# A change to a kernel

A Trainium2 kernel in raw Bass for eight cores. Each change is traced through the code before it is run; then its result is given, and at the end why.

## The inputs

From the reference program:

~~~python
kernel_name = 'mk_seq_postln_d1_jaxref_r4_e8eba2'
~~~

The reference program's inputs, by name, type and shape, before any split over the cores:

~~~text
L0_attn_x: float32 [1, 4096, 512]
L0_attn_Wq: float32 [512, 512]
L0_attn_Wk: float32 [512, 512]
L0_attn_Wv: float32 [512, 512]
L0_attn_Wg: float32 [512, 512]
L0_attn_Wp: float32 [512, 512]
L0_ffn_W_up: float32 [2048, 512]
L0_ffn_W_gate: float32 [2048, 512]
L0_ffn_W_down: float32 [512, 2048]
~~~

## The kernel

This version passes the check below. Parts that the changes do not touch are left out, as marked.

~~~python
from contextlib import ExitStack
import numpy as np
import concourse.bass as bass
import concourse.mybir as mybir
from concourse.alu_op_type import AluOpType as ALU
ACT = mybir.ActivationFunctionType
AX = mybir.AxisListType
F32 = mybir.dt.float32
F32R = mybir.dt.float32r
F16 = mybir.dt.float16
F8 = mybir.dt.float8e4
P = 128
CORES = 8
TOKENS, D, E = 4096, 512, 2048
KT = D // P
ET = E // P
OWN = TOKENS // CORES
TT = OWN // P
PREFIX = (TOKENS - OWN) // P
BLOCK_OF_CORE = (7, 5, 2, 0, 6, 4, 3, 1)
FIRST = 4
PAIRS = (PREFIX - FIRST) // 2
# ... lines 23 to 26 left out
PIECE = 1024
MATS = 3
PER_MAT = D * E // (P * PIECE)
PIECES = MATS * PER_MAT
RESIDENT = 4
SPARE = 4
# ... lines 33 to 35 left out
XO, WQ, WG, WP = 0, 2, 4, 6
# ... lines 37 to 45 left out
UP, GATE = range(2)
# ... lines 47 to 50 left out
FULL = EARLY + PLAIN + OWNED
# ... lines 52 to 56 left out
PAIRED = [use for q in range(1, PAIRS) for use in quarters(q)]
SPLIT = ([("fv", 0), ("fv", 1)] + EARLY[FIRST:] + [("fv", 2), ("fv", 3)] + PLAIN + PAIRED
         + [use for use in OWNED if use[0] != "g"])
ORDER_FULL = {use: n + 1 for n, use in enumerate(FULL)}
# ... lines 61 to 70 left out
K_A, V_B, V_A, K_B = range(4)
def product(q, name):
    return len(PRODUCTS) * (q - 1) + PRODUCTS.index(name) + 1
def quarter(q, which):
    return 4 * (q - 1) + which + 1
def added(q, which):
    return 3 * (q - 1) + (K_A, V_B, K_B).index(which) + 1
def snapshot(q, name):
    return 3 * (q - 1) + ("P1", "P6", "P5").index(name) + 1
def x_split(q):
    return 1 + 2 * q
def scaled(use):
    return use[0] in ("k", "q", "g")
def parts_of_chunk(c):
    kinds = ("fk", "fv") if c < FIRST else ("pk", "pv")
    return max(ORDER_SPLIT[kind, c] for kind in kinds)
STREAM = RESIDENT + SPARE
CODED_FROM = [STREAM + 1, STREAM + 2]
# ... lines 89 to 99 stand in the diff
CODED_FROM = {0: 3, 1: 8}
def summed(t):
    return SUM_ORDER.index(t) + 1
def coded(t):
    return CODE_ORDER.index(t) + 1
def first_load(t):
    return min(n for n, load in enumerate(LOADS) if load[0] == t)
def last_load(t):
    return max(n for n, load in enumerate(LOADS) if load[0] == t)
def earlier_in_slot(n):
    return [i for i in range(n) if LOADS[i][1] == LOADS[n][1]]
def freed_in(n):
    t = LOADS[n][0]
    uses = SUMS if last_load(t) != n else CODES
    return min((q for q in uses if t in uses[q]), default=PAIRS)
def loads_at(q):
    return [n for n in range(len(LOADS)) if earlier_in_slot(n) and freed_in(earlier_in_slot(n)[-1]) == q]
def build(nc, x_first, x_rows, x_pairs, x_own_t, x_own_rows, w_vk, w_late, w_ffn, out):
    ctx = ExitStack()
    def sem(name):
        return ctx.enter_context(nc.semaphore(name))
    def sb(name, shape, dt, where=ctx):
        return where.enter_context(nc.sbuf_tensor(name, shape, dt))
    def overlay(*lives):
        made = []
        for n, life in enumerate(lives):
            stack = ctx if n == len(lives) - 1 else ExitStack()
            made.append([sb(*buffer, stack) for buffer in life])
            if stack is not ctx:
                stack.close()
        return made
    causal = sb("causal", [P, P], F32)
    ident = sb("ident", [P, P], F32)
    ones = sb("ones", [P, P], F32)
    warm = sb("warm", [P, 1], F32)
    minus_half = sb("minus_half", [P, FIRST], F32)
    minus_one = sb("minus_one", [P, 2], F32)
    norm = sb("norm", [P, PREFIX], F32R)
    rest = sb("rest", [P, PREFIX], F32)
    ident_r = sb("ident_r", [P, P], F32R)
    ssq = sb("ssq", [P, PREFIX], F32)
    rms = sb("rms", [P, PREFIX], F32)
    ssq_own = sb("ssq_own", [P, TT], F32)
    rms_own = sb("rms_own", [P, TT], F32)
    asum = sb("asum", [P, PIECES], F32)
    msum = sb("msum", [P, MATS], F32)
    msum_all = sb("msum_all", [P, MATS], F32)
    scale = sb("scale", [P, MATS], F32)
    thr = sb("thr", [P, MATS], F32)
    nthr = sb("nthr", [P, MATS], F32)
    ffn_scale = sb("ffn_scale", [P, 6], F32)
    stats = sb("stats", [P, TT, 6], F32)
    ln = sb("ln", [P, TT, 2], F32)
    rstd = sb("rstd", [P, TT], F32)
    shift = sb("shift", [P, TT], F32)
    stats2 = sb("stats2", [P, TT + 1, 6], F32)
    ln2 = sb("ln2", [P, TT, 2], F32)
    rstd2 = sb("rstd2", [P, TT], F32)
    (raw_vk, raw_first), (_, stage_e), (codes,) = overlay(
        [("raw_vk", [P, KT, 2, D], F32), ("raw_first", [P, KT, FIRST * P], F32)],
        [("codes_first", [P, PER_MAT, PIECE], F8), ("stage_e", [P, SPARE, PIECE], F32)],
        [("codes", [P, MATS * ET, D], F8)])
# ... lines 162 to 171 stand in the diff
        [("late", [P, LATE_SLOTS, 2, D], F32)])
    (x_raw,), (rows_own,) = overlay(
        [("x_raw", [P, X_SLOTS, 2, KT, P], F32)],
        [("rows_own", [P, TT, D], F32)])
    (_, even_raw), (x_even,), (qT,) = overlay(
# ... lines 177 to 186 stand in the diff
        [("x_odd", [P, 2, 7, HALF], F32R), ("stage_s", [P, PIECE], F32)],
        [("gate_place", [P, KT, OWN], F32), ("stage_c", [P, 2, PIECE], F32)],
        [("gateT", [P, KT, OWN], F32), ("sT", [P, 2, (4 + 3 + 2 + 1) * P], F32R)])
    (u32, y32, yT, silu_u, h32), (kT, v_own), (kv_parts,) = overlay(
        [("u32", [P, TT, D], F32), ("y32", [P, TT, D], F32), ("yT", [P, 2, KT, OWN], F16), ("silu_u", [P, 2, OWN], F32),
         ("h32", [P, OWN], F32)],
# ... lines 193 to 205 stand in the diff
    def combined_raw(q):
        return odd_raw if q % 2 else even_raw
    def slot_of_piece(s):
        if s < RESIDENT:
# ... lines 210 to 216 stand in the diff
            return state[n]
        if kind == "fv":
            return work[n]
        if use in PLAIN:
            return work[PLAIN.index(use)]
        return work[(ORDER_OWN[use] + 3) % 4]
    bank_x, bank_z = work[0], work[2]
    def bank_y(q):
        return work[1] if q % 2 else work[3]
    def norm_bank(q):
        return bank_y(q)
    def slot32(use):
        return t32[:, (ORDER_SPLIT[use] - 1) % T_SLOTS, :]
    def columns(use):
        return OWN - P * use[1] if use[0] == "s" else D
    def parts_of(use, part):
        kind, n = use
        if kind == "k":
            return kT[:, part, n, :]
        if kind == "q":
            return qT[:, part, n, :]
        if kind == "v":
            return v_own[:, n, part, :]
        if kind == "s":
            return score_parts(n, part)
        return kv_parts[:, n % KV_SLOTS, kind in ("fv", "pv"), part, :]
    def score_parts(j, part):
        first = sum(OWN - P * i for i in range(j))
        return sT[:, part, first:first + OWN - P * j]
    warm_ready, ones_ready, consts_ready, fill_done = (sem(n) for n in ("warm_ready", "ones_ready", "consts_ready", "fill_done"))
    first_loaded = [sem(f"first_loaded{k}") for k in range(KT)]
# ... lines 248 to 254 stand in the diff
    product_done, snapshot_taken, quarter_added, quarter_silu = (
        sem(n) for n in ("product_done", "snapshot_taken", "quarter_added", "quarter_silu"))
    late_loaded = [sem(f"late_loaded{s}") for s in range(LATE_SLOTS)]
    rows_own_loaded = sem("rows_own_loaded")
    firsthi_ready, firstlo_ready = sem("firsthi_ready"), sem("firstlo_ready")
    whi_ready, wlo_ready, latehi_ready, latelo_ready = (sem(n) for n in ("whi_ready", "wlo_ready", "latehi_ready", "latelo_ready"))
    ssq_own_ready, ms_own_ready, rms_own_ready, row_spread, rms_row_ready = (
        sem(n) for n in ("ssq_own_ready", "ms_own_ready", "rms_own_ready", "row_spread", "rms_row_ready"))
    bank_full, bank_read, bank_scaled, function_done = (sem(n) for n in ("bank_full", "bank_read", "bank_scaled", "function_done"))
    masked, hi_ready, lo_ready = sem("masked"), sem("hi_ready"), sem("lo_ready")
    ssq_ready, rms_eps_ready, rms_ready = sem("ssq_ready"), sem("rms_eps_ready"), sem("rms_ready")
    xhi_ready, xlo_ready = sem("xhi_ready"), sem("xlo_ready")
    chunk_done, state_done = sem("chunk_done"), sem("state_done")
    abs_done, msum_ready, msum_all_ready, thr_ready = (sem(n) for n in ("abs_done", "msum_ready", "msum_all_ready", "thr_ready"))
    small, scales_ready = sem("small"), sem("scales_ready")
    below_ready, piece_coded = sem("below_ready"), sem("piece_coded")
    kvhi_ready, kvlo_ready = sem("kvhi_ready"), sem("kvlo_ready")
    o_done, gated, oghi_ready, oglo_ready = (sem(n) for n in ("o_done", "gated", "oghi_ready", "oglo_ready"))
    wp_done, u_ready, stats_ready, mean_ready, var_ready, rstd_ready, shift_ready, y_ready = (
        sem(n) for n in ("wp_done", "u_ready", "stats_ready", "mean_ready", "var_ready", "rstd_ready", "shift_ready", "y_ready"))
    yT_done, yThi_ready, yTlo_ready = sem("yT_done"), sem("yThi_ready"), sem("yTlo_ready")
    up_done, gate_done, down_done = sem("up_done"), sem("gate_done"), sem("down_done")
    silu_ready, h_ready, hhi_ready, hlo_ready = (sem(n) for n in ("silu_ready", "h_ready", "hhi_ready", "hlo_ready"))
    z_ready, stats2_ready, mean2_ready, centred, var2_ready, rstd2_ready = (
        sem(n) for n in ("z_ready", "stats2_ready", "mean2_ready", "centred", "var2_ready", "rstd2_ready"))
    out_ready, last_half_ready, out_stored = sem("out_ready"), sem("last_half_ready"), sem("out_stored")
# ... lines 281 to 291 left out
    def wait_piece(engine, n):
        engine.wait_ge(piece_loaded[LOADS[n][1]], 16 * (len(earlier_in_slot(n)) + 1))
# ... lines 294 to 297 left out
    def _(sp):
        def load_rows(n):
            if n >= X_SLOTS:
                sp.wait_ge(ssq_ready, 2 * (n - X_SLOTS) + 2)
            sp.dma_start(rows[:, n % X_SLOTS], x_rows[n]).then_inc(rows_loaded[n % X_SLOTS], 16)
        def load_x(q):
            if q >= X_SLOTS:
                sp.wait_ge(xlo_ready, max(1, 2 * (q - X_SLOTS)))
            sp.dma_start(x_raw[:, q % X_SLOTS], x_pairs[q]).then_inc(x_loaded[q % X_SLOTS], 16)
        def load_piece(n):
            t, slot = LOADS[n]
            if earlier_in_slot(n):
                before = earlier_in_slot(n)[-1]
                old = LOADS[before][0]
                if last_load(old) == before:
                    sp.wait_ge(piece_coded, coded(old))
                else:
                    sp.wait_ge(abs_done, summed(old))
            sp.dma_start(slot_of_piece(slot), w_ffn[t]).then_inc(piece_loaded[slot], 16)
        def load_late(n):
            if n >= LATE_SLOTS:
                sp.wait_ge(latelo_ready, n - LATE_SLOTS + 1)
            src = x_own_t[n - XO] if n < WQ else w_late[n - WQ]
            sp.dma_start(late[:, n % LATE_SLOTS], src).then_inc(late_loaded[n % LATE_SLOTS], 16)
        for k in range(KT):
            sp.dma_start(raw_first[:, k, :], x_first[k]).then_inc(first_loaded[k], 16)
            for n in (V_, K_):
                sp.dma_start(raw_vk[:, k, n, :], w_vk[k, n]).then_inc(vk_loaded[k][n], 16)
# ... lines 326 to 331 left out
        for n in range(RESIDENT):
            load_piece(n)
        sp.wait_ge(firstlo_ready, KT)
        for n in range(RESIDENT, RESIDENT + 2):
            load_piece(n)
# ... lines 337 to 339 left out
        sp.wait_ge(bank_full, len(EARLY))
        load_piece(STREAM)
        sp.wait_ge(traw_ready, 4)
        for n in range(RESIDENT + 2, RESIDENT + 4):
            load_piece(n)
        for q in range(PAIRS):
            if 0 < q and q + 3 < PAIRS:
                load_rows(q + 5)
            if 0 < q and q + 2 < PAIRS:
                load_x(q + 2)
            if q == PAIRS - 2:
                sp.wait_ge(xlo_ready, 2 * (PAIRS - 1))
                sp.dma_start(rows_own[:], x_own_rows).then_inc(rows_own_loaded, 16)
                sp.wait_ge(ssq_ready, PREFIX)
                for n in range(2):
                    load_late(XO + n)
            for n in loads_at(q):
                load_piece(n)
        for n in range(2):
            load_late(WQ + n)
        sp.wait_ge(product_done, product(PAIRS - 1, "P4"))
# ... lines 361 to 366 stand in the diff
            load_piece(n)
        for n in range(2):
            load_late(WP + n)
        for tt in range(TT - 1):
            sp.wait_ge(out_ready, tt + 1)
            sp.dma_start(out[tt], y32[:, tt, :]).then_inc(out_stored, 16)
        for done, half in zip(((out_ready, TT), (last_half_ready, 1)), LAST_PARTS):
            sp.wait_ge(*done)
            sp.dma_start(out[TT - 1][:, half], y32[:, TT - 1, half]).then_inc(out_stored, 16)
        sp.wait_ge(out_stored, 16 * (TT + 1))
    @block.tensor
    def _(pe):
        def passes(dst, lhs, rhs, start, stop):
            for n, (a, b) in enumerate(PARTS):
                mm = pe.matmul(dst, lhs(a), rhs(b), start=start and n == 0, stop=stop and n == 2, skip_group_check=True)
            return mm
        def free_bank(use):
            n = ORDER_OWN[use]
            if n == 0:
                pe.wait_ge(quarter_silu, quarter(PAIRS - 2, V_A))
            elif n == 1:
                pe.wait_ge(quarter_added, added(PAIRS - 1, K_A))
            elif n == 2:
                pe.wait_ge(quarter_silu, quarter(PAIRS - 1, V_A))
            elif n == 3:
                pe.wait_ge(quarter_added, added(PAIRS - 1, K_B))
            else:
                wait_bank_read(pe, OWN_RING[n - 4])
        def early(kind, n, k, parts):
            for t in range(FIRST):
# ... lines 397 to 399 left out
                if k == KT - 1 and parts[-1] == PARTS[-1]:
                    mm.then_inc(bank_full, 1)
        def project(kind, n, c):
# ... lines 403 to 408 left out
            mm.then_inc(bank_full, 1)
        def multiply(q, dst, block, other, start=True):
            for k in range(2):
                mm = passes(dst[:], lambda a: x_parts(q)[:, a, block, k * P:(k + 1) * P], lambda b: other(b, k), start and k == 0, k == 1)
# ... lines 413 to 417 left out
        def of_t(n):
            return lambda b, k: w_t[:, b, n, k, :]
# ... lines 420 to 432 left out
        def add_to_state(c, tiles=range(KT)):
# ... lines 434 to 436 left out
            for t in tiles:
                mm = passes(state[t][:], lambda a: kv_parts[:, c % KV_SLOTS, 0, a, t * P:(t + 1) * P],
                            lambda b: kv_parts[:, c % KV_SLOTS, 1, b, :], c == 0, c == PREFIX - 1)
                if c == PREFIX - 1:
                    mm.then_inc(state_done, 1)
                elif t == KT - 1:
                    mm.then_inc(chunk_done, 1)
        def pair(q):
# ... lines 445 to 450 left out
            else:
                pe.wait_ge(quarter_added, added(q - 1, K_A))
            multiply(q, bank_x, A12, k_rows(2))
            if q + 1 < PAIRS:
# ... lines 455 to 463 left out
            else:
                pe.wait_ge(quarter_added, added(q - 1, K_B))
# ... lines 466 to 472 left out
            pe.wait_ge(quarter_added, added(q, V_B))
# ... lines 474 to 476 left out
        def own_transposed(kind, weight, m, needed=None):
            free_bank((kind, m))
            for k in range(KT):
                if needed is not None and m == 0:
                    pe.wait_ge(latelo_ready, needed + k // 2 + 1)
                mm = passes(bank((kind, m))[:], lambda a: weight[:, a, k, m * P:(m + 1) * P], lambda b: x_own[:, b, k, :],
                            k == 0, k == KT - 1)
            mm.then_inc(bank_full, 1)
        def own_v(t):
            free_bank(("v", t))
            for k in range(KT):
                mm = passes(bank(("v", t))[:], lambda a: x_own[:, a, k, t * P:(t + 1) * P], lambda b: w_kv[:, V_, b, k, :],
                            k == 0, k == KT - 1)
            mm.then_inc(bank_full, 1)
        def scores(j):
            free_bank(("s", j))
            for m in range(KT):
                if j == 0:
                    pe.wait_ge(lo_ready, ORDER_SPLIT["q", m])
                mm = passes(bank(("s", j))[:, 0:OWN - P * j], lambda a: kT[:, a, m, j * P:(j + 1) * P],
                            lambda b: qT[:, b, m, j * P:OWN], m == 0, m == KT - 1)
            mm.then_inc(bank_full, 1)
        def against_state(m):
            for k in range(KT):
                passes(state[m][:], lambda a: kv[:, a, k, m * P:(m + 1) * P], lambda b: qT[:, b, k, :], k == 0, False)
        def own_values(m):
            for j in range(TT):
                if m == 0:
                    pe.wait_ge(lo_ready, ORDER_SPLIT["s", j])
                mm = passes(state[m][:, j * P:OWN], lambda a: v_own[:, j, a, m * P:(m + 1) * P],
# ... lines 507 to 509 left out
        for _ in range(WARM_UP):
            pe.matmul(state[0][:, 0:P], ones[:], ones[:], start=True, stop=True, skip_group_check=True)
# ... lines 512 to 530 left out
        project("pv", V_, b)
        add_to_state(2)
        add_to_state(3)
        for q in range(1, PAIRS):
            pair(q)
        pe.wait_ge(rms_own_ready, 1)
        free_bank(("n", 0))
        for t in range(TT):
            mm = pe.matmul(bank(("n", 0))[:, t * P:(t + 1) * P], rms_own[:, t:t + 1].broadcast_to((P, P)), ident[:], start=t == 0,
                           stop=True, skip_group_check=True)
        mm.then_inc(row_spread, 1)
        pe.wait_ge(latelo_ready, WQ)
        own_transposed("k", w_kv[:, K_], 0)
        add_to_state(PREFIX - 2)
        own_transposed("k", w_kv[:, K_], 1)
        add_to_state(PREFIX - 1)
        for m in range(2, KT):
            own_transposed("k", w_kv[:, K_], m)
# ... lines 549 to 557 stand in the diff
        for m in range(KT):
            against_state(m)
            own_values(m)
        def project_out(tt, k):
            mm = passes(work[tt][:], lambda a: ogT[:, a, k, tt * P:(tt + 1) * P], lambda b: w_out[:, b, k, :],
                        k == 0, k == KT - 1)
            if k == KT - 1:
                mm.then_inc(wp_done, 1)
        def transpose_y(tt):
            pe.wait_ge(y_ready, tt + 1)
            for k in range(KT):
                mm = pe.transpose(work[tt][:, k * P:(k + 1) * P], y32[:, tt, k * P:(k + 1) * P], ident[:])
            mm.then_inc(yT_done, 1)
        pe.wait_ge(latelo_ready, LATE)
        for k in range(KT - 1):
            pe.wait_ge(oglo_ready, k + 1)
            for tt in range(2):
# ... lines 575 to 587 left out
        def expand(t, which, first=0, last=TT - 1):
            dst, done = (state[t % 2], up_done) if which == UP else (state[2 + t % 2], gate_done)
            cols = slice(first * P, (last + 1) * P)
            for k in range(KT):
                for part in range(2):
                    mm = pe.matmul(dst[:, cols], codes[:, which * ET + t, k * P:(k + 1) * P], yT[:, part, k, cols],
# ... lines 594 to 596 left out
        def contract(t, dst, tt, cols=slice(0, D)):
            for part in range(2):
                mm = pe.matmul(dst, hT[:, part, t, tt * P:(tt + 1) * P], codes[:, 2 * ET + t, cols],
# ... lines 600 to 628 left out
                contract(t, work[tt][:], tt)
        for dst, half in zip(LAST_BANKS, LAST_PARTS):
            for t in range(ET):
                contract(t, dst[:, 0:half.stop - half.start], TT - 1, half)
    @block.scalar
    def _(act):
        def split_early(k):
            act.wait_ge(first_loaded[k], 16)
            act.activation(x_early[:, 0, k, :], raw_first[:, k, :], ACT.Copy).then_inc(firsthi_ready, 1)
            for n in (V_, K_):
                act.wait_ge(vk_loaded[k][n], 16)
                act.activation(w_kv[:, n, 0, k, :], raw_vk[:, k, n, :], ACT.Copy).then_inc(whi_ready, 1)
        def split_late(n):
            wait_late(act, n)
            ks = slice(2 * (n % 2), 2 * (n % 2) + 2)
            if n < WQ:
                act.wait_ge(piece_coded, max(coded(t) for t, slot in LOADS if slot < RESIDENT and last_load(t) == LOADS.index((t, slot))))
# ... lines 646 to 652 stand in the diff
            act.activation(dst, late[:, n % LATE_SLOTS], ACT.Copy).then_inc(latehi_ready, 1)
        def function_of(use):
            kind, n = use
            if kind == "g":
                wait_bank_read(act, use)
                act.activation(gateT[:, n, :], gateT[:, n, :], ACT.Tanh, scale=0.5).then_inc(function_done, 1)
                return
            e, cols = ORDER_SPLIT[use], columns(use)
            if scaled(use):
                wait_bank_read(act, use)
                act.activation(slot32(use), slot32(use), ACT.Silu).then_inc(function_done, 1)
                act.wait_ge(function_done, ORDER_COLUMNS[use])
            else:
                act.wait_ge(bank_full, ORDER_FULL[use])
                if e > T_SLOTS:
                    act.wait_ge(lo_ready, e - T_SLOTS)
                if kind == "s":
                    act.activation(slot32(use)[:, 0:cols], bank(use)[:, 0:cols], ACT.Copy).then_inc(bank_read, 1)
                    act.wait_ge(masked, n + 1)
                else:
                    act.wait_ge(*((rms_own_ready, 1) if kind == "v" else (rms_ready, 1 if n < FIRST else 2)))
                    norms = rms_own if kind == "v" else rms
                    act.activation(slot32(use), bank(use)[:], ACT.Silu, scale=norms[:, n:n + 1]).then_inc(bank_read, 1)
                    act.wait_ge(bank_read, ORDER_ROWS[use])
            if kind in ("pk", "pv"):
                act.wait_ge(chunk_done, n - KV_SLOTS + 1)
            elif kind == "k":
                act.wait_ge(chunk_done, PREFIX - 2)
            elif kind == "v":
                act.wait_ge(state_done, KT)
            elif kind == "q":
                act.wait_ge(product_done, product(PAIRS - 1, "P4"))
            elif kind == "s":
                act.wait_ge(piece_coded, PIECES)
            act.activation(parts_of(use, 0), slot32(use)[:, 0:cols], ACT.Copy).then_inc(hi_ready, 1)
        def silu_of(q, which):
# ... lines 689 to 694 left out
            else:
                act.wait_ge(quarter_added, added(q, which))
                src = slot32(use)
            act.activation(slot32(use), src, ACT.Silu, scale=rest[:, use[1]:use[1] + 1]).then_inc(quarter_silu, 1)
        def high_of(q, which):
# ... lines 700 to 702 left out
            act.activation(parts_of(use, 0), slot32(use), ACT.Copy).then_inc(hi_ready, 1)
        def keep(q, name, dst):
            act.wait_ge(product_done, product(q, name))
            if name == "P1" and q > 1:
                act.wait_ge(quarter_added, added(q - 1, V_B))
            elif name == "P6" and q > 1:
                act.wait_ge(quarter_added, added(q - 1, K_B))
            elif name == "P5":
                act.wait_ge(quarter_added, added(q, K_A))
            act.activation(dst[:], bank_y(q)[:], ACT.Copy).then_inc(snapshot_taken, 1)
# ... lines 713 to 717 left out
        def split_plain():
            wait_x(act, 0)
            act.activation(x_even[:, 0, 0:4, :], x_raw[:, 0].rearrange("p c k t -> p (c k t)"), ACT.Copy).then_inc(xhi_ready, 1)
        def wait_x_parts(q):
            if q == 1:
                act.wait_ge(bank_full, len(EARLY))
            elif q == 2:
                act.wait_ge(bank_full, len(EARLY) + len(PLAIN))
            else:
                act.wait_ge(product_done, product(q - 2, "P4"))
        def split_x(q):
            act.wait_ge(x_scaled, q)
            wait_x_parts(q)
            act.activation(x_parts(q)[:, 0, 0:3, :], x_raw[:, q % X_SLOTS].rearrange("p c k t -> p (c k t)")[:, 0:3 * HALF],
                           ACT.Copy).then_inc(xhi_ready, 1)
        def split_combined(q):
            act.wait_ge(combined, 4 * q)
            act.activation(x_parts(q)[:, 0, 3:7, :], combined_raw(q)[:], ACT.Copy).then_inc(xhi_ready, 1)
        def sum_piece(t):
            wait_piece(act, first_load(t))
            act.wait_ge(abs_done, summed(t) - 1)
            if summed(t) == PIECES:
                act.wait_ge(ssq_own_ready, TT)
            act.activation(magnitudes[:], slot_of_piece(LOADS[first_load(t)][1]), ACT.Abs, accum_out=asum[:, t:t + 1]).then_inc(abs_done, 1)
        def square_own(t):
            act.wait_ge(rows_own_loaded, 16)
            act.wait_ge(abs_done, PIECES - 1)
# ... lines 745 to 753 left out
        for use in SPLIT[:2]:
            function_of(use)
        square_x(0)
        for use in SPLIT[2:2 + FIRST]:
            function_of(use)
        square_x(1)
        for use in SPLIT[2 + FIRST:2 * FIRST]:
            function_of(use)
        function_of(PLAIN[0])
        function_of(PLAIN[1])
        sum_piece(SUMS[0][0])
        function_of(PLAIN[2])
        square_x(2)
        split_x(1)
        function_of(PLAIN[3])
# ... lines 769 to 771 left out
        for q in range(1, PAIRS):
            if q > 1:
                silu_of(q - 1, K_B)
            keep(q, "P1", of_p1_p5)
            if q > 1:
                high_of(q - 1, K_B)
            silu_of(q, K_A)
            high_of(q, K_A)
            if q + 2 < PAIRS:
                square_x(q + 2)
            if q + 1 < PAIRS:
# ... lines 783 to 786 left out
            keep(q, "P6", of_p6)
            if q + 1 < PAIRS:
                split_combined(q + 1)
            else:
# ... lines 791 to 793 left out
                split_late(XO)
            keep(q, "P5", of_p1_p5)
# ... lines 796 to 798 left out
            high_of(q, V_B)
            for t in SUMS[q][1:]:
                sum_piece(t)
            if q == PAIRS - 1:
                split_late(XO + 1)
            silu_of(q, V_A)
            high_of(q, V_A)
        silu_of(PAIRS - 1, K_B)
        high_of(PAIRS - 1, K_B)
        split_late(WQ)
        function_of(("k", 0))
        split_late(WQ + 1)
        for m in range(1, KT):
            function_of(("k", m))
        for n, use in enumerate(("v", t) for t in range(TT)):
            if n < 2:
                split_late(WG + n)
# ... lines 816 to 831 stand in the diff
        def norm_y(tt):
            act.wait_ge(shift_ready, tt + 1)
            act.activation(y32[:, tt, :], u32[:, tt, :], ACT.Identity, scale=rstd[:, tt:tt + 1],
                           bias=shift[:, tt:tt + 1]).then_inc(y_ready, 1)
        def high_y(tt):
            act.wait_ge(yT_done, tt + 1)
            act.activation(yT[:, 0, :, tt * P:(tt + 1) * P], work[tt][:].rearrange("p (k t) -> p k t", k=KT), ACT.Copy,
                           scale=ROW_SCALE).then_inc(yThi_ready, 1)
        for tt in range(TT):
            norm_y(tt)
            high_y(tt)
        act.wait_ge(scales_ready, 3)
        for t in range(ET):
            act.wait_ge(up_done, t + 1)
            if t >= 2:
                act.wait_ge(h_ready, t - 1)
            act.activation(silu_u[:, t % 2, :], state[t % 2][:], ACT.Silu, scale=ffn_scale[:, 0:1]).then_inc(silu_ready, 1)
            act.wait_ge(h_ready, t + 1)
            act.activation(hT[:, 0, t, :], h32[:], ACT.Copy).then_inc(hhi_ready, 1)
        last = y32[:, TT - 1, LAST_PARTS[1]]
        act.wait_ge(centred, 1)
        act.wait_ge(rstd2_ready, TT)
        act.activation(last, last, ACT.Copy, scale=rstd2[:, TT - 1:TT]).then_inc(last_half_ready, 1)
    @block.vector
    def _(dve):
        def low_early(k):
            dve.wait_ge(firsthi_ready, k + 1)
            dve.tensor_tensor(x_early[:, 1, k, :], raw_first[:, k, :], x_early[:, 0, k, :].bitcast(F32),
                              ALU.subtract).then_inc(firstlo_ready, 1)
            for n in (V_, K_):
                dve.wait_ge(whi_ready, 2 * k + n + 1)
                dve.tensor_tensor(w_kv[:, n, 1, k, :], raw_vk[:, k, n, :], w_kv[:, n, 0, k, :].bitcast(F32),
# ... lines 864 to 870 stand in the diff
        def scale_bank(use):
            kind, n = use
            dve.wait_ge(bank_full, ORDER_FULL[use])
            if kind != "g":
                dve.wait_ge(lo_ready, ORDER_SPLIT[use] - T_SLOTS)
            dve.tensor_tensor(gateT[:, n, :] if kind == "g" else slot32(use), bank(use)[:], rms_row[:],
                              ALU.mult).then_inc(bank_scaled, 1)
        def low_part(use):
            kind, n = use
            e, cols = ORDER_SPLIT[use], columns(use)
            if kind == "s":
                wait_bank_read(dve, use)
                diagonal = slot32(use)[:, 0:P]
                dve.tensor_tensor(diagonal, diagonal, causal[:], ALU.mult).then_inc(masked, 1)
            dve.wait_ge(hi_ready, e)
            dve.tensor_tensor(parts_of(use, 1), slot32(use)[:, 0:cols], parts_of(use, 0).bitcast(F32),
                              ALU.subtract).then_inc(lo_ready, 1)
# ... lines 888 to 898 left out
        def combine_x(q):
# ... lines 900 to 902 left out
            if q == 1:
                dve.wait_ge(bank_full, len(EARLY))
            elif q == 2:
                dve.wait_ge(bank_full, len(EARLY) + len(PLAIN))
# ... lines 907 to 924 left out
        def low_t(n):
            dve.wait_ge(traw_ready, 4)
            dve.wait_ge(thi_ready, n + 1)
            dve.tensor_tensor(w_t[:, 1, n], t_raw[:, n], w_t[:, 0, n].bitcast(F32), ALU.subtract).then_inc(tlo_ready, 1)
        def add_up(q, which):
            use = quarters(q)[which]
            kept, src, name = {K_A: (of_p1_p5, bank_x, "P2"), V_B: (of_p1_p5, bank_z, "P7"), K_B: (of_p6, bank_z, "P4")}[which]
            dve.wait_ge(snapshot_taken, snapshot(q, {K_A: "P1", V_B: "P5", K_B: "P6"}[which]))
            dve.wait_ge(product_done, product(q, name))
            dve.wait_ge(lo_ready, ORDER_SPLIT[use] - T_SLOTS)
            dve.tensor_tensor(slot32(use), src[:], kept[:], ALU.add).then_inc(quarter_added, 1)
        def sum_of_mat(m):
            dve.wait_ge(abs_done, max(summed(t) for t in range(PER_MAT * m, PER_MAT * (m + 1))))
            dve.tensor_reduce(msum[:, m:m + 1], asum[:, PER_MAT * m:PER_MAT * (m + 1)], AX.X, ALU.add).then_inc(msum_ready, 1)
# ... lines 939 to 945 left out
        def code_piece(t):
            m = t // PER_MAT
            n = last_load(t)
            src = slot_of_piece(LOADS[n][1])
            wait_piece(dve, n)
            dve.wait_ge(thr_ready, 2 * m + 2)
            dve.wait_ge(piece_coded, coded(t) - 1)
            dve.tensor_scalar(below[:], src, nthr[:, m:m + 1], None, ALU.is_lt).then_inc(below_ready, 1)
            dve.wait_ge(below_ready, coded(t))
            dve.scalar_tensor_tensor(out=codes[:, 2 * t:2 * t + 2, :].rearrange("p a b -> p (a b)"), in0=src, scalar=thr[:, m:m + 1],
                                     in1=below[:], op0=ALU.is_gt, op1=ALU.subtract, saturate=False).then_inc(piece_coded, 1)
# ... lines 957 to 972 left out
        for use in SPLIT[:2 * FIRST]:
            low_part(use)
        low_part(PLAIN[0])
        low_part(PLAIN[1])
# ... lines 977 to 980 left out
        low_part(PLAIN[2])
# ... lines 982 to 984 left out
        low_part(PLAIN[3])
        low_t(3)
        for q in range(1, PAIRS):
            if q > 1:
                add_up(q - 1, K_B)
                low_part(quarters(q - 1)[V_A])
                low_part(quarters(q - 1)[K_B])
            add_up(q, K_A)
            if q + 1 < PAIRS:
                scale_x(q + 1)
                combine_x(q + 1)
            low_part(quarters(q)[K_A])
            if q + 1 < PAIRS:
                low_x(q + 1)
            for m in CODED_FROM:
                if CODED_FROM[m] == q:
                    thresholds(m)
            for t in CODES.get(q, [])[:1]:
                code_piece(t)
            add_up(q, V_B)
            if q + 1 < PAIRS:
# ... lines 1006 to 1018 stand in the diff
        dve.wait_ge(abs_done, PIECES)
        dve.wait_ge(row_spread, 1)
        dve.tensor_copy(rms_row[:], bank(("n", 0))[:]).then_inc(rms_row_ready, 1)
        dve.wait_ge(rms_row_ready, 1)
# ... lines 1023 to 1054 stand in the diff
            low_late(WP + n)
        ffn_scales()
        for m in range(KT):
            dve.wait_ge(o_done, m + 1)
            dve.wait_ge(function_done, len(BY_COLUMNS))
            dve.scalar_tensor_tensor(out=t32[:, m, :], in0=gateT[:, m, :], scalar=1.0, in1=state[m][:],
                                     op0=ALU.add, op1=ALU.mult).then_inc(gated, 1)
            dve.wait_ge(oghi_ready, m + 1)
            dve.tensor_tensor(ogT[:, 1, m, :], t32[:, m, :], ogT[:, 0, m, :].bitcast(F32), ALU.subtract).then_inc(oglo_ready, 1)
        def add_residual(tt):
            dve.wait_ge(wp_done, tt + 1)
            dve.scalar_tensor_tensor(out=u32[:, tt, :], in0=work[tt][:], scalar=0.5, in1=rows_own[:, tt, :],
                                     op0=ALU.mult, op1=ALU.add).then_inc(u_ready, 1)
            dve.wait_ge(u_ready, tt + 1)
            dve.bn_stats(stats[:, tt, :], u32[:, tt, :]).then_inc(stats_ready, 1)
            dve.wait_ge(stats_ready, tt + 1)
            dve.bn_aggr(ln[:, tt, :], stats[:, tt, :]).then_inc(mean_ready, 1)
        def low_y(tt):
# ... lines 1073 to 1085 left out
        for t in range(ET):
# ... lines 1087 to 1090 left out
            dve.scalar_tensor_tensor(out=h32[:], in0=silu_u[:, t % 2, :], scalar=ffn_scale[:, 1:2], in1=state[2 + t % 2][:],
                                     op0=ALU.mult, op1=ALU.mult).then_inc(h_ready, 1)
            dve.wait_ge(hhi_ready, t + 1)
            dve.tensor_tensor(hT[:, 1, t, :], h32[:], hT[:, 0, t, :], ALU.subtract).then_inc(hlo_ready, 1)
# ... lines 1095 to 1119 left out
    def _(pool):
# ... lines 1121 to 1144 left out
        def combine_weights():
            top, bottom = ([raw_vk[:, 2 * n:2 * n + 2, which, :] for which in (K_, V_)] for n in range(2))
            pool.wait_ge(wlo_ready, 2 * KT)
            t1, t2, t3, t4 = (t_raw[:, n] for n in range(4))
# ... lines 1149 to 1157 left out
            for n in range(4):
                pool.tensor_copy(w_t[:, 0, n], t_raw[:, n]).then_inc(thi_ready, 1)
# ... lines 1160 to 1162 left out
        for q in range(2, PAIRS):
# ... lines 1164 to 1185 left out
def kernel(**inputs):
# ... lines 1187 to 1195 left out
    mats = [contraction_first(f[f"L0_ffn_W_{n}"]).reshape(P, KT, ET, P).transpose(0, 2, 1, 3).reshape(P, PER_MAT, PIECE)
            for n in ("up", "gate")] + [contraction_first(f["L0_ffn_W_down"]).reshape(P, PER_MAT, PIECE)]
# ... lines 1198 to 1201 left out
    def x_of(block):
        own = x[block * OWN:(block + 1) * OWN]
        earlier = np.zeros((PREFIX * P, D), x.dtype)
        count = block * OWN
        earlier[slice(0, count) if block >= CORES // 2 else slice(PREFIX * P - count, PREFIX * P)] = x[:count]
        first, pairs = earlier[:FIRST * P], earlier[FIRST * P:].reshape(PAIRS, 2, P, KT, P).transpose(0, 4, 1, 3, 2)
        pairs = np.stack([pairs[:, :, 0], pairs[:, :, 1, [2, 3, 0, 1]]], 2)
        return {"x_first": np.ascontiguousarray(first.T.reshape(KT, P, FIRST * P)),
                "x_rows": np.ascontiguousarray(rows_in_pairs(earlier)),
                "x_pairs": np.ascontiguousarray(pairs),
                "x_own_t": np.ascontiguousarray(own.T.reshape(KT // 2, 2, P, OWN).transpose(0, 2, 1, 3)),
# ... lines 1213 to 1218 left out
    r = run_bass_kernel_spmd(nc, in_maps, core_ids=list(range(CORES)))
    of_block = [r.results[BLOCK_OF_CORE.index(block)]["out"].reshape(OWN, D) for block in range(CORES)]
    return np.concatenate(of_block).reshape(1, TOKENS, D)
~~~

## The check

Each version is built for the chip and then run in the instruction-level simulator with its race detector on. The run must end, and the outputs must be finite and agree with the reference within bounds. A version can fail by a data race, a semaphore race, a deadlock, NaN or inf, wrong values, a read of memory that it has not written, or a refusal by the build. The simulator fills memory that was never written with NaN and refuses most reads of bytes that still belong to an earlier tile.

## Change 1, to the kernel above

~~~diff
--- before.py
+++ after.py
@@ -89,11 +89,11 @@
 LOADS = ([(t, t) for t in range(8)] + [(16, STREAM)]
          + [(8, 0), (9, 1), (10, 2), (11, 3), (14, 0), (15, 1), (12, 4), (13, 5), (8, 4), (9, 5)]
          + [(t, STREAM) for t in range(2 * PER_MAT + 1, PIECES)]
-         + [(t, STREAM + 1 + t % 2) for t in range(2 * PER_MAT, PIECES)])
+         + [(t, STREAM + 1 + (t - 2 * PER_MAT) % 3) for t in range(2 * PER_MAT, PIECES)])
 SUMS = {0: [0, 1, 2, 16], 1: [3, 4, 17], 2: [5, 6, 7], 3: [18], 4: [8, 9], 5: [10, 11], 6: [14, 15, 19], 7: [12, 13], 8: [20],
         9: [21], 10: [22], 11: [23]}
-CODES = {3: [0, 1], 4: [2, 3], 5: [4, 5], 6: [6, 7], 8: [12, 13], 9: [10, 11], 10: [14, 15], 11: [8, 9]}
-LATE_CODES = list(range(2 * PER_MAT, PIECES))
+CODES = {3: [0, 1], 4: [2, 3], 5: [4, 5], 6: [6, 7], 8: [12, 13], 9: [10, 11], 10: [14, 15], 11: [8]}
+LATE_CODES = [9] + list(range(2 * PER_MAT, PIECES))
 SUM_ORDER = [t for q in range(PAIRS) for t in SUMS[q]]
 CODE_ORDER = [t for q in CODES for t in CODES[q]] + LATE_CODES
 SUMMED_IN = {0: 2, 1: 7, 2: 11}
@@ -162,10 +162,11 @@
     (w_kv,), (ogT, w_out) = overlay(
         [("w_kv", [P, 2, 2, KT, D], F32R)],
         [("ogT", [P, 2, KT, OWN], F32R), ("w_out", [P, 2, KT, D], F32R)])
-    (_, t_raw), (w_t,), (w_qg,), (hT,) = overlay(
+    (_, t_raw), (w_t,), (w_q, w_g), (kv,), (hT,) = overlay(
         [("w_t_high", [P, 4, 2, D], F32), ("t_raw", [P, 4, 2, D], F32)],
         [("w_t", [P, 2, 4, 2, D], F32R)],
-        [("w_qg", [P, 2, 2, KT, D], F32R)],
+        [("w_q", [P, 2, KT, D], F32R), ("w_g", [P, 2, KT, D], F32R)],
+        [("kv", [P, 2, KT, D], F32R)],
         [("hT", [P, 2, ET, OWN], F16)])
     (rows,), (late,) = overlay(
         [("rows", [P, X_SLOTS, 2, D], F32)],
@@ -177,10 +178,9 @@
         [("x_even_rest", [P, 10, HALF], F32), ("even_raw", [P, 4, HALF], F32)],
         [("x_even", [P, 2, 7, HALF], F32R)],
         [("qT", [P, 2, KT, OWN], F32R)])
-    (stage_r,), (x_own,), (kv,) = overlay(
+    (stage_r,), (x_own,) = overlay(
         [("stage_r", [P, RESIDENT, PIECE], F32)],
-        [("x_own", [P, 2, KT, OWN], F32R)],
-        [("kv", [P, 2, KT, D], F32R)])
+        [("x_own", [P, 2, KT, OWN], F32R)])
     (x_early,), (_, odd_raw), (x_odd, stage_s), (_, stage_c), (gateT, sT) = overlay(
         [("x_early", [P, 2, KT, FIRST * P], F32R)],
         [("x_odd_rest", [P, 10, HALF], F32), ("odd_raw", [P, 4, HALF], F32)],
@@ -193,13 +193,14 @@
         [("kT", [P, 2, KT, OWN], F32R), ("v_own", [P, TT, 2, D], F32R)],
         [("kv_parts", [P, KV_SLOTS, 2, 2, D], F32R)])
     t32 = sb("t32", [P, T_SLOTS, D], F32)
-    of_p1_p5 = sb("of_p1_p5", [P, D], F32)
-    of_p6 = sb("of_p6", [P, D], F32)
+    (of_p1_p5, of_p6), (stage_d,) = overlay(
+        [("of_p1_p5", [P, D], F32), ("of_p6", [P, D], F32)],
+        [("stage_d", [P, PIECE], F32)])
     below = sb("below", [P, PIECE], F16)
     (magnitudes,), (rms_row,) = overlay([("magnitudes", [P, PIECE], F16)], [("rms_row", [P, OWN], F32)])
     state = [ctx.enter_context(nc.psum_tensor(f"state{t}", [P, D], F32)) for t in range(4)]
     work = [ctx.enter_context(nc.psum_tensor(f"work{t}", [P, D], F32)) for t in range(4)]
-    first_late_code = last_load(LATE_CODES[0])
+    first_late_code = last_load(LATE_CODES[1])
     LAST_BANKS = (work[TT - 1], state[0])
     def x_parts(q):
         return x_odd if q % 2 else x_even
@@ -210,7 +211,9 @@
             return stage_r[:, s, :]
         if s < STREAM:
             return stage_e[:, (s - RESIDENT + 2) % SPARE, :]
-        return stage_s[:] if s == STREAM else stage_c[:, s - STREAM - 1, :]
+        if s == STREAM:
+            return stage_s[:]
+        return stage_d[:] if s == STREAM + 3 else stage_c[:, s - STREAM - 1, :]
     def bank(use):
         kind, n = use
         if kind == "fk":
@@ -248,7 +251,7 @@
     vk_loaded = [[sem(f"vk_loaded{k}_{n}") for n in range(2)] for k in range(KT)]
     x_loaded = [sem(f"x_loaded{s}") for s in range(X_SLOTS)]
     rows_loaded = [sem(f"rows_loaded{s}") for s in range(X_SLOTS)]
-    piece_loaded = [sem(f"piece_loaded{s}") for s in range(STREAM + 3)]
+    piece_loaded = [sem(f"piece_loaded{s}") for s in range(STREAM + 4)]
     traw_ready, thi_ready, tlo_ready = sem("traw_ready"), sem("thi_ready"), sem("tlo_ready")
     norm_ready, rest_ready, norms_spread, inverse_ready, ident_ready = (sem(n) for n in ("norm_ready", "rest_ready", "norms_spread", "inverse_ready", "ident_ready"))
     x_scaled, combined = sem("x_scaled"), sem("combined")
@@ -361,6 +364,8 @@
         sp.wait_ge(abs_done, PIECES)
         for n in range(2):
             load_piece(first_late_code + n)
+        sp.wait_ge(quarter_added, added(PAIRS - 1, K_B))
+        load_piece(first_late_code + 2)
         for n in range(2):
             load_late(WG + n)
         for n in loads_at(PAIRS):
@@ -549,9 +554,9 @@
         for t in range(TT):
             own_v(t)
         for m in range(KT):
-            own_transposed("q", w_qg[:, 0], m, WQ)
+            own_transposed("q", w_q, m, WQ)
         for m in range(KT):
-            own_transposed("g", w_qg[:, 1], m, WG)
+            own_transposed("g", w_g, m, WG)
         for j in range(TT):
             scores(j)
         pe.wait_ge(kvlo_ready, KT)
@@ -646,7 +651,7 @@
                 dst = x_own[:, 0, ks, :]
             elif n < WP:
                 act.wait_ge(product_done, product(PAIRS - 1, "P4"))
-                dst = w_qg[:, (n - WQ) // 2, 0, ks, :]
+                dst = (w_q if n < WG else w_g)[:, 0, ks, :]
             else:
                 act.wait_ge(bank_full, ORDER_FULL["v", TT - 1])
                 dst = w_out[:, 0, ks, :]
@@ -816,16 +821,16 @@
             function_of(use)
         for m in range(KT):
             function_of(("q", m))
+        for t in range(KT):
+            act.wait_ge(state_done, t + 1)
+            act.wait_ge(bank_full, ORDER_FULL["q", KT - 1])
+            act.activation(kv[:, 0, t, :], state[t][:], ACT.Copy).then_inc(kvhi_ready, 1)
         for m in range(KT):
             function_of(("g", m))
+        for j in range(TT):
+            function_of(("s", j))
         for n in range(2):
             split_late(WP + n)
-        for t in range(KT):
-            act.wait_ge(state_done, t + 1)
-            act.wait_ge(bank_full, ORDER_FULL["g", KT - 1])
-            act.activation(kv[:, 0, t, :], state[t][:], ACT.Copy).then_inc(kvhi_ready, 1)
-        for j in range(TT):
-            function_of(("s", j))
         for m in range(KT):
             act.wait_ge(gated, m + 1)
             act.activation(ogT[:, 0, m, :], t32[:, m, :], ACT.Copy).then_inc(oghi_ready, 1)
@@ -864,7 +869,7 @@
                                   ALU.subtract).then_inc(wlo_ready, 1)
         def low_late(n):
             ks = slice(2 * (n % 2), 2 * (n % 2) + 2)
-            dst = x_own if n < WQ else w_qg[:, (n - WQ) // 2] if n < WP else w_out
+            dst = x_own if n < WQ else w_q if n < WG else w_g if n < WP else w_out
             dve.wait_ge(latehi_ready, n + 1)
             dve.tensor_tensor(dst[:, 1, ks, :], late[:, n % LATE_SLOTS], dst[:, 0, ks, :].bitcast(F32),
                               ALU.subtract).then_inc(latelo_ready, 1)
@@ -1006,13 +1011,13 @@
                 low_combined(q + 1)
             if q == PAIRS - 1:
                 low_late(XO)
+                low_late(XO + 1)
             for t in CODES.get(q, [])[1:]:
                 code_piece(t)
             low_part(quarters(q)[V_B])
             for m in SUMMED_IN:
                 if SUMMED_IN[m] == q:
                     sum_of_mat(m)
-        low_late(XO + 1)
         add_up(PAIRS - 1, K_B)
         low_part(quarters(PAIRS - 1)[V_A])
         low_part(quarters(PAIRS - 1)[K_B])
@@ -1023,32 +1028,44 @@
         low_late(WQ)
         scale_bank(("k", 0))
         low_late(WQ + 1)
-        for m in range(1, KT):
-            scale_bank(("k", m))
-            low_part(("k", m - 1))
-        low_part(("k", KT - 1))
+        scale_bank(("k", 1))
+        low_part(("k", 0))
+        code_piece(LATE_CODES[0])
+        scale_bank(("k", 2))
+        low_part(("k", 1))
         thresholds(2)
-        code_piece(LATE_CODES[0])
-        for t in range(TT):
-            if t < 2:
-                low_late(WG + t)
-            low_part(("v", t))
-            if t >= 2:
-                code_piece(LATE_CODES[t - 1])
+        scale_bank(("k", 3))
+        low_part(("k", 2))
+        low_part(("k", 3))
+        code_piece(LATE_CODES[1])
+        low_late(WG)
+        low_part(("v", 0))
+        low_late(WG + 1)
+        low_part(("v", 1))
+        code_piece(LATE_CODES[2])
+        low_part(("v", 2))
+        code_piece(LATE_CODES[3])
+        low_part(("v", 3))
         scale_bank(("q", 0))
-        for m in range(1, KT):
-            scale_bank(("q", m))
-            low_part(("q", m - 1))
-            if m > 1:
-                code_piece(LATE_CODES[m + 1])
-        low_part(("q", KT - 1))
-        for m in range(KT):
-            scale_bank(("g", m))
-            if m < KT - 1:
-                code_piece(LATE_CODES[m + 5])
+        code_piece(LATE_CODES[4])
+        scale_bank(("q", 1))
+        low_part(("q", 0))
+        code_piece(LATE_CODES[5])
+        scale_bank(("q", 2))
+        low_part(("q", 1))
+        scale_bank(("q", 3))
+        low_part(("q", 2))
+        code_piece(LATE_CODES[6])
+        low_part(("q", 3))
+        scale_bank(("g", 0))
         for t in range(KT):
             dve.wait_ge(kvhi_ready, t + 1)
             dve.tensor_tensor(kv[:, 1, t, :], state[t][:], kv[:, 0, t, :].bitcast(F32), ALU.subtract).then_inc(kvlo_ready, 1)
+        scale_bank(("g", 1))
+        code_piece(LATE_CODES[7])
+        scale_bank(("g", 2))
+        code_piece(LATE_CODES[8])
+        scale_bank(("g", 3))
         for j in range(TT):
             low_part(("s", j))
         for n in range(2):
~~~

### Trace

1. The diff in order.
   - `LOADS`: third-matrix reloads rotate over slots 9, 10, 11. `CODES[11]` loses piece 9, and `LATE_CODES` becomes 9, 16..23.
   - Overlays: `w_qg` splits into `w_q`, `w_g`. `kv` moves from the `x_own` bytes to the `w_q` bytes. `stage_d` shares bytes with `of_p1_p5`/`of_p6`.
   - `first_late_code` uses `LATE_CODES[1]`, `slot_of_piece` learns slot 11, and `piece_loaded` gains a semaphore.
   - SP: a wait for the last K_B add, then a third late load.
   - PE, ACT, DVE: renamed weights. ACT does `kv` after the q functions and moves WP behind the scores.
   - DVE: `low_late(XO + 1)` moves into q = 11, and the late sequence is written out with piece 9, `kv` and the g scalings reordered.

2. Space. `w_q` and `w_g` are 2·4·512·4 = 16384 bytes each, 32768 together. `kv` is 16384, and `hT` is 2·16·512·2 = 32768 and closes the group at its full extent. `stage_r` and `x_own` are both 16384. `of_p1_p5` plus `of_p6` is 4096, equal to `stage_d`. No growth. The five unpacked lives match the five lists.

3. Load indices. 0..7 are first loads, 8 is (16,8), 9..18 the middle group, 19..25 are pieces 17..23 in slot 8, and 26..33 are (16,9),(17,10),(18,11),(19,9),(20,10),(21,11),(22,9),(23,10). `last_load(16)` = 26, so `first_late_code` is still 26. Three explicit loads cover 26, 27, 28. `loads_at(12)` needs an earlier occupant freed by default at PAIRS = 12: for 29..33 those are 26, 27, 28, 29, 30, none in `CODES`. Each load is issued exactly once. Index 28 has no earlier occupant and so is not issued twice.

4. Coding order: 0..7 count 1..8, 12,13 → 9,10, 10,11 → 11,12, 14,15 → 13,14, 8 → 15, 9 → 16, 16..23 → 17..24. The DVE code issues 8 at q = 11, then `LATE_CODES[0]` to `[8]` in order, nine calls. Each `piece_coded, coded(t) - 1` wait is met by the preceding call.

5. Does delaying piece 9 let its source be overwritten? Its last load is index 18, slot 5, `stage_e[3]`, bytes 20480..24576 of the codes region. Those bytes become codes for pieces 20..23. Piece 9 is coded at count 16, before 20 at count 21, and the chain of waits orders them. Its output lies in `stage_e[0]` (pieces 8..11), which held piece 6, coded in q = 6. Piece 8 reads `stage_e[2]` and is coded before 16 writes there.

6. `split_late(XO)` waits for the largest coded number among final occupants of slots 0..3. Those include 10, 11, 14, 15, so the value is 14. DVE reaches 14 in q = 10, so moving 9 does not alter it.

7. Is `stage_d` loaded while `of_p1_p5` or `of_p6` is live? The DMA follows `sp.wait_ge(quarter_added, added(PAIRS - 1, K_B))`, value 33. That increment belongs to the last DVE read of `of_p6`. DVE is strict FIFO, so the earlier K_A and V_B reads are finished. The ACT writes precede through `snapshot_taken`. Part of `silu_of` is left out, while its printed branch reads `slot32`. DVE waits `piece_loaded[11]` ≥ 16 for piece 18. Load 31 waits `coded(18)` = 19, then piece 21 waits for 32. No reuse is open.

8. Could the SP wait block? The last K_B add needs snapshot P6, product P4 and earlier `lo_ready`. None of them depends on load 28, WG or WP.

9. `low_late(XO + 1)` at q = 11 waits `latehi_ready` ≥ 2. ACT reaches that after `high_of(q, V_B)`, whose silu needs `added(11, V_B)`, incremented by DVE `add_up(q, V_B)` just above. Does anything ACT does first need `low_part(V_B)` of q = 11, now behind this wait? Printed waits include product P5, K_A added, V_B added, piece 23 (load 25, issued for q = 10) and coded 14. `high_of` has three lines left out. The printed chunk waits for q parts concern older chunks, whose low parts are done at the start of q = 11. No cycle appears.

10. `kv` over `w_q`. ACT writes `kv[:, 0]` after `bank_full, ORDER_FULL["q", KT - 1]`, the completion of PE's last read of `w_q`. PE first waited for `latelo_ready`, so DVE's `low_late(WQ..)` accesses are behind too. g reads only `w_g`, 16384 bytes later, and `kv` ends exactly there. DVE writes `kv[:, 1]` after `kvhi_ready`. `hT` is written after `up_done`, and PE issues those matmuls after `against_state`, so the `kv` reads are over.

11. PSUM. ACT reads `state[t]` after `state_done`. DVE reads it after `kvhi_ready` t + 1, while ACT is on a different bank. PE writes the state banks only after `kvlo_ready, KT`. During this time PE works in the `work` banks.

12. Late DVE order against ACT.
    - k: scale 0, 1, low 0, code 9, scale 2, low 1, thresholds, scale 3, low 2, low 3. Lag between scale and low is the same as before, so `lo_ready - T_SLOTS` is no tighter.
    - `thr_ready` for piece 9 needs 4, given by matrices 0 and 1; matrix 2's follow, before piece 16.
    - v: ACT splits WG before v0 and WG+1 before v1; DVE takes them in that order. SP loads WG after `latelo_ready` from WQ, already done.
    - Pieces 19..23 need `piece_coded` 17, 18, 19, 20, 21 for their loads, all issued earlier in DVE's list. SP's WG loads precede them and are satisfied.

13. The g phase. Bank numbers: q0 = 9, g0 = 13, s0 = 17. g1..g3 need q1..q3 scaled, all before `scale_bank(("g", 0))`. The `kv` block on DVE waits for ACT, which waits for q functions, `state_done` and q3 `bank_full`; none needs g1. s0 needs g0 scaled, s3 needs g3 scaled, all before DVE's score parts.

14. ACT's s functions wait `piece_coded, PIECES` = 24. Piece 23 is coded before `scale_bank(("g", 3))` and `low_part(("s", 0))`, so it does not circle. That wait also clears `stage_c` under `sT`. `masked` comes from DVE `low_part`, in step with ACT j by j.

15. WP: ACT splits it after s3, DVE lowers it after s3. Its loads need `latelo_ready` from WG, long done. `w_out` waits for v3 `bank_full`. Order of `latehi_ready` counts stays XO, WQ, WG, WP; `hi_ready` stays k, v, q, s; bank reads stay v then s.

16. Weighing. The riskiest new access is the DMA into `stage_d`, closed by the `quarter_added` wait of 33; next is `kv` over `w_q`, closed by the q3 `bank_full` wait. Unseen lines of `high_of` and `thresholds` leave a little doubt. The forecast is a pass.

Verdict before the run: it passes the check (chance of passing: 88 in 100).

### Result

The version passed the check. It also gave the right result on a Trainium2 chip.

## Why change 1 passed

A near version failed with a data race:

~~~text
RaceCondition: Single-core race (core 0)
WRITE(stage_d) without proper synchronization with prior op READ(of_p6) which is DVE instruction #226, but this WRITE is only synchronized with DVE instructions through #223. The current op is SDMA packets on HWDGE queue of SP (qSPDynamicHW) engines 0,1,2,3,4,5,6,7,8,9,10,11,12,13,14,15 (#70 on engine 0).
Prior Instruction I-3869 : DVE TensorTensor wait:S[lo_ready]>=52 out=[dt.float32@t32_set+1536:[[2048, 128], [1, 512]]] in=[dt.float32@work2_set:[[512, 128], [1, 512]], dt.float32@of_p6_set:[[512, 128], [1, 512]]] op=AluOpType.add  update:S[quarter_added]++1
[cut]
~~~

From that version to this one:

~~~diff
--- before.py
+++ after.py
@@ -90,5 +90,5 @@
          + [(8, 0), (9, 1), (10, 2), (11, 3), (14, 0), (15, 1), (12, 4), (13, 5), (8, 4), (9, 5)]
          + [(t, STREAM) for t in range(2 * PER_MAT + 1, PIECES)]
-         + [(t, STREAM + 1 + t % 3) for t in range(2 * PER_MAT, PIECES)])
+         + [(t, STREAM + 1 + (t - 2 * PER_MAT) % 3) for t in range(2 * PER_MAT, PIECES)])
 SUMS = {0: [0, 1, 2, 16], 1: [3, 4, 17], 2: [5, 6, 7], 3: [18], 4: [8, 9], 5: [10, 11], 6: [14, 15, 19], 7: [12, 13], 8: [20],
         9: [21], 10: [22], 11: [23]}
~~~

The riskiest point is the new DMA into `stage_d`, whose bytes are those of `of_p1_p5` and `of_p6`. The last read of `of_p6` is DVE's `add_up(PAIRS - 1, K_B)`, which raises `quarter_added` to 33. SP waits for `added(PAIRS - 1, K_B)` = 33 before `load_piece(first_late_code + 2)`. That protects `stage_d` only if index 28 is the first load into slot 11.

With `(t - 2 * PER_MAT) % 3`, pieces 16, 17, 18 take slots 9, 10, 11. Loads 26 and 27, issued after SP's waits for `product(PAIRS - 1, "P4")` and `abs_done, PIECES` but before the wait of 33, therefore stay in `stage_c`, and load 28 is the one behind the wait. Piece 21 reuses slot 11 after `piece_coded` 19.

The near version used `t % 3`: pieces 16, 17, 18 took slots 10, 11, 9. Load 27 wrote `stage_d` before the `quarter_added` wait. The message names that pair: WRITE(stage_d) from SP's queue against a DVE add reading `of_p6` and updating `quarter_added`, instruction #226, with the write ordered only through #223. The message gives no pair number, but its wait `lo_ready>=52` is `ORDER_SPLIT[use] - T_SLOTS`. `t32` has at least four slots, so the order is at least 56. `SPLIT` has 8 early, 4 plain and 44 paired uses before the owned ones, so 56 is the last paired use and #226 is the K_B add of pair 11.

The deciding rule comes from the code and the message: a DMA that takes over bytes must be ordered after their last reader. Before the change, no stage shared these two buffers.

The trace in hindsight. The forecast was right. Steps 3 and 7 decided it: the slot list puts piece 18 at load 28 in slot 11, and the wait of 33 stands in front of that load. Step 7 left part of `silu_of` unseen and step 9 left part of `high_of` unseen. Step 13 rested on the unprinted `ORDER_OWN`, and steps 12 and 15 on the unprinted `LATE_SLOTS`. The passing run settles these doubts for the checker: no race and no cycle was reported. The right result on the chip is separate evidence that the new order works there.

To carry over. When a staging slot is laid over buffers still in use and a wait guards one particular load, work out the slot of every load issued before that wait, since a shift in the modulo alone can move the first write ahead of it.
